# A change to a kernel

A Trainium2 kernel in raw Bass. Each change is traced through the code before it is run; then its result is given, and at the end why.

## The inputs

The reference program's inputs, by name, type and shape:

~~~text
x: float32 [64, 32, 512]
itok_Bx16_0_63: int32 [64, 16]
itok_B_207_1644: int32 [64]
itok_B_0_7: int32 [64]
itok_B_0_23: int32 [64]
itok_B_4_50: int32 [64]
L0_cond_Wq: float32 [4096, 512]
L0_cond_Wk: float32 [1024, 512]
L0_cond_Wv: float32 [1024, 512]
L0_cond_Wo: float32 [512, 4096]
L0_cond_q_norm_w: float32 [128]
L0_cond_k_norm_w: float32 [128]
L0_cond_k_cache: float32 [64, 32, 8, 128]
L0_cond_v_cache: float32 [64, 32, 8, 128]
L1_cond_W: float32 [512, 512]
L1_cond_Wr: float32 [8, 512]
L1_cond_A: float32 [8, 16, 512]
L1_cond_B: float32 [8, 512, 16]
L2_cond_W: float32 [512, 512]
L2_cond_b: float32 [512]
L2_cond_lora_As: float32 [32, 512, 16]
L2_cond_lora_Bs: float32 [32, 16, 512]
L3_cond_A: float32 [64, 512, 16]
L3_cond_B: float32 [64, 16, 512]
~~~

## The kernel

This version passes the check below. Parts that the changes do not touch are left out, as marked.

~~~python
from contextlib import ExitStack
import numpy as np
import concourse.bass as bass
from concourse import mybir
from concourse.alu_op_type import AluOpType as ALU
ACT = mybir.ActivationFunctionType
AX = mybir.AxisListType
F32 = mybir.dt.float32
F32R = mybir.dt.float32r
I32 = mybir.dt.int32
U32 = mybir.dt.uint32
P = 128
B, S, D = 64, 32, 512
DC = D // P
TOK = B * S
TB = P // S
NT = TOK // P
HQ, HK, HD = 32, 8, 128
REP = HQ // HK
NPP, PSIZE, PAGES = 16, 32, 64
# ... lines 21 to 23 left out
ROWS = REP * S
QUARTER = 4
# ... lines 26 to 41 left out
R2, LORA_SCALING = 16, 2.0
R3 = 16
ER = E * R1
LOWS = TB * R2
# ... lines 46 to 51 left out
def at_least(engine, sem, value):
    if not (isinstance(value, int) and value <= 0):
# ... lines 54 to 58 left out
def decoder(nc, x_t, x_rows, w_qkv, wo_t, q_norm_w, k_norm_w, inv_freq, k_pages, v_rows, block_table, seqlens,
            lang, slot2, slot3, w1_t, wr_a_t, b1_rows, w2_t, bias2, a2_rows, b2_rows, b3_rows, a3_rows, out):
    with ExitStack() as whole:
        def sem(name):
            return whole.enter_context(nc.semaphore(name))
        ident = whole.enter_context(nc.sbuf_tensor("ident", [P, P], F32))
# ... lines 65 to 75 left out
        with nc.Block() as block, ExitStack() as ctx:
            def sb(name, shape, dt=F32):
                return ctx.enter_context(nc.sbuf_tensor(name, shape, dt))
# ... lines 79 to 94 left out
            def load_keys(sp, b, par):
                sp.dma_start(k_t[:, par, NPP].rearrange("p g n -> p (g n)"),
                             k_dram[bass.ds(b, 1)].rearrange("b d n -> (b d) n")).then_inc(qk_in[par], 16)
                _, page = nc.values_load_multi_w_load_instructions(
                    pages[0:1, bass.ds(b * NPP, NPP)], engines=[mybir.EngineType.SP], min_val=0,
                    max_val=PAGES - 1, skip_runtime_bounds_check_because="the table names pages of the cache")
                for i in range(NPP):
                    sp.dma_start(k_t[:, par, i].rearrange("p g n -> p (g n)"),
                                 k_pages[bass.ds(page[i], 1)].rearrange("b d n -> (b d) n")).then_inc(qk_in[par], 16)
            def load_queries(sp, b, par):
                sp.dma_start(q_t[:, par].rearrange("p g n -> p (g n)"),
                             q_dram[bass.ds(b, 1)].rearrange("b d n -> (b d) n")).then_inc(qk_in[par], 16)
            def name_values(b, par):
                nc.gpsimd.tensor_add(v_row[:, par], page_row[:, bass.ds(b * KC, KC)],
                                     in_page_i[:, :].broadcast_to([P, KC])).then_inc(v_named, 1)
            def gather_values(pool, par, c):
                pool.indirect_dma_start(
                    out=v_c[:, par, c], out_offset=None, in_=v_rows[:, :],
                    in_offset=bass.IndirectOffsetOnAxis(ap=v_row[:, par, c:c + 1], axis=0)).then_inc(v_in[par], 16)
            raw = nc.alloc_sbuf_tensor_at("raw", [P, 2, TB * CH * S], F32, offset=q_start)
            place = [k_start]
            def after(name, shape, halves=""):
                at, n = place[0], int(np.prod(shape[1:])) * 4
                place[0] = at + n
                whole_one = nc.alloc_sbuf_tensor_at(name, shape, F32, offset=at)
                return (whole_one, nc.alloc_sbuf_tensor_at(halves, shape, F32R, offset=at)) if halves else whole_one
            wo_late, lo_late = after("wo_late", [P, HQ - WO_EARLY, D], "lo_late")
            o_hi_done, o_split = sem("o_hi_done"), sem("o_split")
            o_hi = nc.alloc_sbuf_tensor_at("o_hi", [P, 2, CH, P], F32R, offset=place[0])
            place[0] += 2 * CH * P * 4
            wr_a = after("wr_a", [P, DC, E + ER])
            b1, b1_lo = after("b1", [ER, D], "b1_lo")
# ... lines 127 to 133 stand in the diff
            o_lo = nc.alloc_sbuf_tensor_at("o_lo", [P, 2, CH, P], F32R, offset=place[0])
            place[0] += 2 * CH * P * 4
            assert place[0] <= v_start + KC * HK * HD * 4
            early_bytes = place[0] - q_start
            raw_in = [sem(f"raw_in{i}") for i in range(NCH)]
            x_rows_in, w_small_in = sem("x_rows_in"), sem("w_small_in")
            def load_chunk(sp, t, c):
                src = o_dram[bass.ds(t * TB, TB), :, c * CH * S:(c + 1) * CH * S]
                sp.dma_start(raw[:, c % 2].rearrange("p (b n) -> p b n", b=TB), src.rearrange("b d n -> d b n"))\
                    .then_inc(raw_in[c], 16)
            def split_upper(act, t, c):
                act.wait_ge(raw_in[c], 16 * t + 16)
                nc.scalar.activation(o_hi[:, c % 2].rearrange("p h (b s) -> p b h s", s=S),
                                     raw[:, c % 2].rearrange("p (b h s) -> p b h s", b=TB, s=S), ACT.Copy)\
                    .then_inc(o_hi_done, 1)
            def split_lower(dve, t, c):
                dve.wait_ge(o_hi_done, t * NCH + c + 1)
                nc.vector.tensor_tensor(o_lo[:, c % 2].rearrange("p h (b s) -> p b h s", s=S),
                                        raw[:, c % 2].rearrange("p (b h s) -> p b h s", b=TB, s=S),
                                        o_hi[:, c % 2].bitcast(F32).rearrange("p h (b s) -> p b h s", s=S),
                                        ALU.subtract).then_inc(o_split, 1)
            def load_x(sp, t):
                sp.dma_start(x1[:, :], x_rows[bass.ds(t * P, P), :]).then_inc(x_rows_in, 16)
# ... lines 157 to 168 left out
            projected, copied = project(nc, block, sem, ident, *tables, q_t, k_t, v_c, v_named, wo_early, wo_start, stored, loads, x_t, w_qkv, q_norm_w, k_norm_w,
                    inv_freq, block_table, seqlens, q_dram, k_dram, v_dram)
            own_summed, o_out = attend(nc, block, sem, projected, copied, ident, *tables, q_t, k_t, v_c, qk_in, v_in, v_named, wo_early, wo_in, lo_early, hi_early,
# ... lines 172 to 174 left out
            buffers = (raw, wo_late, lo_late, w1, w1_lo, o_hi, o_lo, o_split, wr_a, b1, b1_lo, bias, x1, up2, up2_lo, down2)
            finish(nc, block, sem, own_summed, o_out, ident, wo_early, wo_in, lo_early, hi_early, early_split, o_stored, buffers, q_start, early_bytes,
                   raw_in, x_rows_in, w_small_in, load_chunk, load_x, load_weights, split_upper, split_lower, lang, slot2, slot3, a2_rows, b2_rows, b3_rows, a3_rows, out)
def project(nc, block, sem, ident, seq_f, pages, page_row, in_page_i, key_index, q_t, k_t, v_c, v_named, wo_early, wo_start, stored, loads,
            x_t, w_qkv, q_norm_w, k_norm_w, inv_freq, block_table, seqlens, q_dram, k_dram, v_dram):
# ... lines 180 to 183 left out
    GROUPS = NT // QUARTER
    QKS = (NQ + NK) * NT
    assert KIND[0] == KIND[-1] == "v" and "v" not in KIND[1:-1]
    with ExitStack() as ctx:
        def sb(name, shape, dt=F32):
            return ctx.enter_context(nc.sbuf_tensor(name, shape, dt))
        def part(buffer, start, shape, dt=F32):
            names = " ".join(f"d{i}" for i in range(len(shape) - 1))
            sizes = {f"d{i}": n for i, n in enumerate(shape[1:])}
# ... lines 193 to 281 left out
        def stored_before(g):
            return 16 * sum(1 if KIND[i // GROUPS] == "v" else QUARTER * TB for i in range(g % 2, g, 2))
# ... lines 284 to 293 left out
        def _(sp):
            half = QUARTER * P // 2
            sp.dma_start(x_raw[:, 0, :, 0:half], x_t[0][:, :, 0:half]).then_inc(x_first, 16)
            for c in range(DC):
                sp.dma_start(w_raw[:, 0, c], w_qkv[ORDER[0]][:, c]).then_inc(w_first[c], 16)
            sp.dma_start(x_raw[:, 0, :, half:2 * half], x_t[0][:, :, half:2 * half]).then_inc(x_in[0], 16)
            sp.dma_start(x_raw[:, 1], x_t[1]).then_inc(x_in[1], 16)
# ... lines 301 to 306 left out
            for q in range(2, NT // QUARTER):
                sp.wait_ge(x_split, X_DONE[q - 2])
                sp.dma_start(x_raw[:, q % 2], x_t[q]).then_inc(x_in[q % 2], 16)
# ... lines 310 to 323 left out
            def store(s, g):
                buf, i = stage[:, g % 2], ORDER[s]
                last = (s * GROUPS + g + 1) * QUARTER
                if KIND[s] == "v":
                    sp.wait_ge(staged_v, v_before(last))
# ... lines 329 to 332 left out
                else:
                    to, at = (q_dram, i * HS * S) if KIND[s] == "q" else (k_dram, (i - NQ) * HS * S)
                    for t in range(QUARTER):
                        sp.wait_ge(staged_qk, qk_before(last - QUARTER + t + 1))
                        for a in range(TB):
                            dst = to[(g * QUARTER + t) * TB + a, :, at:at + HS * S].rearrange("(c e) n -> e c n", e=S)
# ... lines 339 to 347 left out
        def _(pool):
            nc.gpsimd.memset(ident[:, :], 0.0).then_inc(ident_done, 1)
            pool.wait_ge(ident_done, 1)
            nc.gpsimd.affine_select(out=ident[:, :], in_=ident[:, :], compare_op=ALU.not_equal, fill=1.0,
                                    base=0, pattern=[[-1, P]], channel_multiplier=1).then_inc(ident_done, 1)
            pool.wait_ge(ident_done, 2)
            for i in range(TB):
                nc.gpsimd.iota(in_page_i[PSIZE * i:PSIZE * (i + 1), :], [[0, 1]], base=0, channel_multiplier=1)\
                    .then_inc(iota_done, 1)
            pool.wait_ge(iota_done, TB)
            nc.gpsimd.iota(key_i[:, :], [[1, L]], base=0, channel_multiplier=0).then_inc(iota_done, 1)
            pool.wait_ge(iota_done, TB + 1)
# ... lines 360 to 408 left out
        def _(act):
            def upper(k):
# ... lines 411 to 415 left out
                nc.scalar.activation(x_hi[:, :, cols], x_raw[:, q % 2, :, raw], ACT.Copy).then_inc(x_hi_done, 1)
# ... lines 417 to 423 left out
            def stage_values(n):
                act.wait_ge(mm_done, n + 1)
                wait_stage(n)
                nc.scalar.activation(stage_of(n), acc_of(n)[:, :], ACT.Copy).then_inc(staged_v, 1)
# ... lines 428 to 433 left out
            def drain(n):
# ... lines 435 to 438 left out
                for h in range(HS):
                    last = nc.scalar.activation(normed[:, i, h], acc_of(n)[:, h * HD:(h + 1) * HD], ACT.Copy,
                                                scale=rstd[:, i, h:h + 1])
                last.then_inc(drained, 1)
            def square(n):
# ... lines 444 to 446 left out
                for h in range(HS):
                    last = nc.scalar.activation(squares[:, i, h], acc_of(n)[:, h * HD:(h + 1) * HD], ACT.Square,
                                                accum_out=sumsq[:, i, h:h + 1])
                last.then_inc(squared, 1)
            upper(0)
            for c in range(DC):
                act.wait_ge(w_first[c], 16)
                nc.scalar.activation(w_hi[:, 0, c], w_raw[:, 0, c], ACT.Copy).then_inc(w_hi_done, 1)
# ... lines 455 to 472 left out
        def _(dve):
# ... lines 474 to 478 left out
            def lower(k):
                cols, q, raw = piece(k)
                dve.wait_ge(x_hi_done, k + 1)
                nc.vector.tensor_tensor(x_lo[:, :, cols], x_raw[:, q % 2, :, raw], x_hi[:, :, cols].bitcast(F32),
                                        ALU.subtract).then_inc(x_split, 1)
            nc.vector.memset(eps[:, :], RMS_EPS)
            lower(0)
            for c in (0, 2):
                dve.wait_ge(w_hi_done, c + 1)
                nc.vector.tensor_tensor(w_lo[:, 0, c], w_raw[:, 0, c], w_hi[:, 0, c].bitcast(F32), ALU.subtract)\
# ... lines 489 to 491 left out
            dve.wait_ge(iota_done, TB + 2)
# ... lines 493 to 495 left out
            for i in range(TB):
                q = slice(PSIZE * i, PSIZE * (i + 1))
                last = nc.vector.tensor_scalar(pos[q, :], seq_f[q, i::TB], in_page[q, 0:1], None, ALU.add)
            link(last)
            link(nc.vector.tensor_tensor(angle, pos.unsqueeze(2).broadcast_to([P, NT, HALF]),
                                         freq.unsqueeze(1).broadcast_to([P, NT, HALF]), ALU.mult))
            link(nc.vector.tensor_scalar(turns, angle, 1.0 / TWO_PI, ROUND, ALU.mult, ALU.add))
            lower(4)
            link(nc.vector.tensor_scalar(turns, turns, ROUND, None, ALU.subtract))
            link(nc.vector.scalar_tensor_tensor(out=reduced, in0=turns, scalar=-TWO_PI_HI, in1=angle,
                                                op0=ALU.mult, op1=ALU.add))
            link(nc.vector.scalar_tensor_tensor(out=reduced, in0=turns, scalar=-TWO_PI_LO, in1=reduced,
                                                op0=ALU.mult, op1=ALU.add))
# ... lines 509 to 511 left out
            link(nc.vector.tensor_scalar(turns, reduced, TWO_PI / 4, -TWO_PI, ALU.is_gt, ALU.mult))
# ... lines 513 to 516 left out
            for i, norm in enumerate((norm_q, norm_k)):
                nc.vector.tensor_scalar(minus_norm[:, i], norm[:, HALF:HD], -1.0, None, ALU.mult).then_inc(minus_done, 1)
            for i in range(TB):
                q = slice(PSIZE * i, PSIZE * (i + 1))
                nc.vector.tensor_scalar(page_row[q, :].rearrange("p (b c) -> p b c", c=KC),
                                        pages[q, :].rearrange("p (b c i) -> p b c i", c=KC, i=TB)[:, :, :, i],
                                        float(PSIZE), None, ALU.mult)
# ... lines 524 to 526 left out
            for half in (slice(0, HALF), slice(HALF, HD)):
                nc.vector.tensor_tensor(straight["q"][:, :, half], cos, norm_q[:, half].unsqueeze(1).broadcast_to([P, NT, HALF]),
                                        ALU.mult).then_inc(straight_q_done, 1)
            dve.wait_ge(straight_q_done, 2)
            dve.wait_ge(crossed_q_done, 2)
            def go_straight(n):
# ... lines 533 to 537 left out
                nc.vector.tensor_tensor(part_s[:, i], normed[:, i],
                                        straight[kind(n)][:, t].unsqueeze(1).broadcast_to([P, HS, HD]),
                                        ALU.mult).then_inc(straight_done, 1)
            def cross(n):
# ... lines 542 to 544 left out
                for lo, hi in ((0, HALF), (HALF, 0)):
                    last = nc.vector.tensor_tensor(
                        part_c[:, i, :, lo:lo + HALF], normed[:, i, :, hi:hi + HALF],
                        cr[:, t, lo:lo + HALF].unsqueeze(1).broadcast_to([P, HS, HALF]), ALU.mult)
                last.then_inc(crossed_done, 1)
# ... lines 550 to 561 left out
            def turn(n):
# ... lines 563 to 568 left out
            for n in range(NT, TILES):
# ... lines 570 to 576 left out
                if is_qk(n - 4):
                    turn(n - 4)
        @block.tensor
        def _(pe):
            pe.wait_ge(ident_done, 2)
            def first_tile():
# ... lines 583 to 591 left out
                for c in range(DC):
                    last = pe.matmul(bank, x_hi[:, c, toks], w_lo[:, 0, c], start=False, stop=c == DC - 1)
                last.then_inc(mm_done, 1)
            def multiply(n):
# ... lines 596 to 605 left out
                for c in range(DC):
                    pe.matmul(bank, x_hi[:, c, toks], w_hi[:, s % 2, c], start=c == 0, stop=False)
                    pe.matmul(bank, x_hi[:, c, toks], w_lo[:, s % 2, c], start=False, stop=False)
                    last = pe.matmul(bank, x_lo[:, c, toks], w_hi[:, s % 2, c], start=False, stop=c == DC - 1)
                last.then_inc(mm_done, 1)
# ... lines 611 to 614 left out
def attend(nc, block, sem, projected, copied, ident, seq_f, pages, page_row, in_page_i, key_index, q_t, k_t, v_c, qk_in, v_in, v_named, wo_early,
# ... lines 616 to 621 left out
    QUAD = P // S
    QUADS = HK // QUAD
    SLOTS_P = QUAD
    LAG = 3
    OWN_AFTER = 6
    with ExitStack() as ctx:
        def sb(name, shape, dt=F32):
            return ctx.enter_context(nc.sbuf_tensor(name, shape, dt))
        def ps(name, shape):
            return ctx.enter_context(nc.psum_tensor(name, shape, F32))
# ... lines 632 to 634 left out
        own = sb("own", [P, 2, QUAD, S])
# ... lines 636 to 645 left out
        def own_of(n):
            return own[:, n // QUAD % 2].rearrange("p u s -> p (u s)")
# ... lines 648 to 652 left out
        own_turned = sem("own_weights_turned")
        own_out = sem("own_weights_out")
# ... lines 655 to 673 left out
        def _(sp):
            def load_v_own(b, par):
                at_least(sp, own_summed, b - 1)
                for a in range(QUAD):
                    src = v_dram[bass.ds(b * S, S), :].rearrange("s (q a d) -> s q a d", a=QUAD, d=HD)[:, :, a]
                    sp.dma_start(v_own[a * S:(a + 1) * S, par], src).then_inc(v_own_in[par], 16)
            def store(b, par):
                sp.wait_ge(o_out, b * QUAD + QUAD)
                sp.dma_start(o_dram[bass.ds(b, 1)].rearrange("b d n -> (b d) n"),
                             o_t[:, par].rearrange("p g n -> p (g n)")).then_inc(o_stored[par], 16)
            def emit(p):
                for par in range(2):
                    b = p * 2 + par
                    early = isinstance(b, int)
# ... lines 688 to 707 left out
            for par in range(2):
                sp.wait_ge(o_stored[par], 16 * TB // 2)
# ... lines 710 to 737 left out
        def _(act):
            def pt_evacuate(n, i):
                act.wait_ge(turned, n + 1)
                at_least(act, summed, n - 1)
                nc.scalar.activation(p_t[:, i].rearrange("p c n -> p (c n)"), pt[i][:, :], ACT.Copy).then_inc(pt_out, 1)
            def own_evacuate(quad):
                act.wait_ge(own_turned, quad + 1)
                at_least(act, own_summed, quad // QUADS)
                nc.scalar.activation(own_t[:, quad % QUADS], pt[0][:, 0:ROWS], ACT.Copy).then_inc(own_out, 1)
            def o_evacuate(b, bank):
# ... lines 748 to 751 left out
                nc.scalar.activation(to, o_banks[bank][:, 0:QUADS * ROWS].rearrange("p (q n) -> p q n", q=QUADS), ACT.Copy)\
# ... lines 753 to 780 left out
        def _(dve):
            def build_mask(b, par):
                nc.vector.tensor_scalar(mask[:, par, 0:L], key_index[:, :], seq_f[:, bass.ds(b, 1)], NEG,
                                        ALU.is_ge, ALU.mult).then_inc(masked_in, 1)
# ... lines 785 to 787 left out
            def normalise(j):
                inverse = inv_sum[:, j % 2:j % 2 + 1]
                nc.vector.tensor_scalar(own[:, j // QUAD % 2, j % QUAD], probs[:, j % SLOTS_P, L:KEYS], inverse, None, ALU.mult)\
                    .then_inc(normed, 1)
                nc.vector.tensor_scalar(probs[:, j % SLOTS_P, 0:L], probs[:, j % SLOTS_P, 0:L], inverse, None, ALU.mult)\
                    .then_inc(normed, 1)
            def emit(p, first):
# ... lines 795 to 799 left out
                for j in range(UNITS):
# ... lines 801 to 809 left out
                    if n >= 1:
                        if (n - 1) % QUAD == 0:
                            at_least(dve, own_turned, (n - 1) // QUAD - 1)
# ... lines 813 to 826 left out
        def _(pe):
            def score(n, p, j):
# ... lines 829 to 834 left out
                for columns, slots in ((slice(BANK - CUT * PSIZE, BANK), slice(0, CUT)),
                                       (slice(BANK, BANK - CUT * PSIZE + KEYS), slice(CUT, NPP + 1))):
                    last = pe.matmul(s_bank[:, columns].rearrange("p (s t) -> p s t", t=PSIZE), q_t[:, par, g],
                                     k_t[:, par, slots, g], start=True, stop=True)
                last.then_inc(scored, 1)
            def weigh_values(n):
# ... lines 841 to 846 left out
                for c in range(KC):
                    last = pe.matmul(o_of(n), v_c[:, par, c, g * HD:(g + 1) * HD], p_t[:, i, c], start=g < QUAD and c == 0,
                                     stop=False)
                last.then_inc(summed, 1)
# ... lines 851 to 853 left out
            def weigh_own(b):
                pe.wait_ge(v_own_in[b % 2], 16 * QUAD * (b // 2 + 1))
                pe.wait_ge(own_out, (b + 1) * QUADS)
                for q in range(QUADS):
                    for a in range(QUAD):
                        rows = slice(a * S, (a + 1) * S)
                        last = pe.matmul(o_of(q * QUAD + a), v_own[rows, b % 2, q], own_t[rows, q], start=False,
                                         stop=q == QUADS - 1)
                last.then_inc(own_summed, 1)
            def turn_own(quad):
                pe.wait_ge(pt_out, (quad * QUAD + OWN_AFTER - LAG - 1) + 1)
                pe.transpose(pt[0][:, 0:ROWS], own_of(quad * QUAD), ident[:, :]).then_inc(own_turned, 1)
            def turn(n):
# ... lines 867 to 871 left out
                if n % QUAD == 0:
                    at_least(pe, own_out, n // QUAD)
                for c in range(KC):
                    last = pe.transpose(pt[i][:, c * ROWS:(c + 1) * ROWS], probs[:, n % SLOTS_P, c * P:(c + 1) * P], ident[:, :])
                last.then_inc(turned, 1)
            def emit(p, first):
                for j in range(UNITS):
# ... lines 879 to 886 left out
                    if n >= 2:
                        turn(n - 2)
            def tail(p):
                n = p * UNITS
                weigh_values(n - 4)
                turn(n - 2)
                weigh_values(n - 3)
                turn(n - 1)
# ... lines 895 to 900 left out
def finish(nc, block, sem, own_summed, o_out, ident, wo_early, wo_in, lo_early, hi_early, early_split, o_stored, buffers, early_start, early_bytes,
           raw_in, x_rows_in, w_small_in, load_chunk, load_x, load_weights, split_upper, split_lower, lang, slot2, slot3, a2_rows, b2_rows, b3_rows, a3_rows, out):
    GATE_STEPS = 10
    assert R2 == R3
    with ExitStack() as ctx:
        def sb(name, shape, dt=F32):
            return ctx.enter_context(nc.sbuf_tensor(name, shape, dt))
        def ps(name, shape):
            return ctx.enter_context(nc.psum_tensor(name, shape, F32))
        raw, wo_late, lo_late, w1, w1_lo, o_hi, o_lo, o_split, wr_a, b1, b1_lo, bias, x1, up2, up2_lo, down2 = buffers
        assert nc.sbuf_base == early_start
        sb("early_buffers", [P, early_bytes // 4])
        hi_late = sb("hi_late", [P, HQ - HI_EARLY, D], F32R)
        w2_at = nc.sbuf_base
        w2 = sb("w2", [P, DC, D])
        w2_lo = nc.alloc_sbuf_tensor_at("w2_lo", [P, DC, D], F32R, offset=w2_at)
        w1_hi = sb("w1_hi", [P, DC, D], F32R)
        w2_hi = sb("w2_hi", [P, DC, D], F32R)
        ends = [o_start(nc) + i * D * 4 for i in range(4)]
        x = nc.alloc_sbuf_tensor_at("x", [P, D], F32, offset=ends[0])
        x_t = nc.alloc_sbuf_tensor_at("x_t", [P, DC, P], F32, offset=ends[1])
        xt_hi = nc.alloc_sbuf_tensor_at("xt_hi", [P, DC, P], F32R, offset=ends[2])
        xt_lo = nc.alloc_sbuf_tensor_at("xt_lo", [P, DC, P], F32R, offset=ends[3])
        low = sb("low", [P, ER])
        low_halves = sb("low_halves", [P, 2 * ER], F32R)
        low_t = sb("low_t", [P, 2, P], F32R)
        b1_hi = sb("b1_hi", [ER, D], F32R)
        up3_at = nc.sbuf_base
        up3 = sb("up3", [2 * LOWS, D])
        up3_lo = nc.alloc_sbuf_tensor_at("up3_lo", [2 * LOWS, D], F32R, offset=up3_at)
# ... lines 931 to 939 stand in the diff
        expert = sb("expert", [P, E])
        slots = sb("slots", [1, NT, 2, TB], I32)
        logits = sb("logits", [P, E])
        lang_bias = sb("lang_bias", [P, E])
        highest = sb("highest", [P, 1])
        top = sb("top", [P, E])
        top_i = sb("top_i", [P, E], U32)
        top_f = sb("top_f", [P, E])
        gap = sb("gap", [P, 1])
        ratio = sb("ratio", [P, 1])
        denom = sb("denom", [P, 1])
        gate = sb("gate", [P, 2])
        gates1 = sb("gates1", [P, E])
        gates = sb("gates", [P, E])
        assert nc.sbuf_base <= hi_start(nc)
        projs = [ps("proj0", [P, D]), None]
        turn = ps("turn", [P, D])
        wide = ps("wide", [P, D])
# ... lines 958 to 963 stand in the diff
        x1_done, x2_done, x2b_done, x3_done, x4_done = (sem(f"x{i}_done") for i in ("1", "2", "2b", "3", "4"))
        x_turned, xt_out = sem("x_turned"), sem("xt_out")
        slim_done, low_done, low_turned, low_out = sem("slim_done"), sem("low_done"), sem("low_turned"), sem("low_out")
        wide_done = sem("wide_done")
        w_hi_done, w_lo_done = sem("fixed_hi_done"), sem("fixed_lo_done")
        up_hi_done, up_split = [sem("up2_hi_done"), sem("up3_hi_done")], [sem("up2_split"), sem("up3_split")]
        low_step = sem("low_step")
        xt_hi_done, xt_lo_done = sem("xt_hi_done"), sem("xt_lo_done")
        gate_step, gap_done, ratio_done, gates_done = sem("gate_step"), sem("gap_done"), sem("ratio_done"), sem("gates_done")
        down_in, up_in = [sem("down2_in"), sem("down3_in")], [sem("up2_in"), sem("up3_in")]
        out_stored = sem("out_stored")
        LAYERS = 3
        WO_PIECE = 2
        FIRST_PIECE = HI_EARLY // WO_PIECE
        PIECES = range(FIRST_PIECE, HQ // WO_PIECE)
        POOL_PIECES = (FIRST_PIECE + 1, FIRST_PIECE + 5)
        CHUNK_AFTER = {FIRST_PIECE + 1: 2, FIRST_PIECE + 5: 3}
        def of_heads(early, late, h0, h1):
            return early[:, h0:h1] if h1 <= WO_EARLY else late[:, h0 - WO_EARLY:h1 - WO_EARLY]
        def low_width(layer):
            return (ER, LOWS, LOWS)[layer]
        def wo_raw(k):
            return of_heads(wo_early, wo_late, k * WO_PIECE, (k + 1) * WO_PIECE)
        def wo_lower(k):
            h0, h1 = k * WO_PIECE, (k + 1) * WO_PIECE
            return of_heads(lo_early, lo_late, h0, h1), wo_raw(k), hi_late[:, h0 - HI_EARLY:h1 - HI_EARLY].bitcast(F32)
        def split_before(pieces, k):
            return sum(i <= k for i in pieces)
        DVE_PIECES = [k for k in PIECES if k not in POOL_PIECES]
        @block.sync
        def _(sp):
            def follow_chunk(t, c):
                at_least(sp, o_split, t * NCH + c - 1)
                load_chunk(sp, t, c)
            def gather(t, i, wait):
                rows_d, rows_u = (a2_rows, b3_rows)[i], (b2_rows, a3_rows)[i]
                down, up = (down2, down3)[i], ups[i][0]
                _, slot = nc.values_load_multi_w_load_instructions(
                    slots[0:1, bass.ds(t, 1), i].rearrange("o t a -> o (t a)"), engines=[mybir.EngineType.SP],
                    min_val=0, max_val=rows_d.shape[0] - 1, skip_runtime_bounds_check_because="slots name adapters")
# ... lines 1004 to 1011 stand in the diff
            def store(t):
                sp.wait_ge(x4_done, t + 1)
                sp.dma_start(out[bass.ds(t * P, P), :], x[:, :]).then_inc(out_stored, 16)
            for i, ids in enumerate((slot2, slot3)):
                sp.dma_start(slots[0:1, :, i], ids.rearrange("(o t a) -> o t a", o=1, a=TB)).then_inc(slots_in, 16)
            sp.dma_start(lang_i[:, :], lang).then_inc(lang_in, 16)
            follow_chunk(0, 2)
            follow_chunk(0, 3)
            load_weights(sp, w2)
            sp.wait_ge(slots_in, 16 * 2)
            gather(0, 0, False)
            for par in range(2):
                sp.wait_ge(o_stored[par], 16 * (B // 2))
            follow_chunk(1, 0)
            gather(0, 1, False)
            for c in range(1, NCH - 1):
                follow_chunk(1, c)
# ... lines 1029 to 1047 left out
        def _(pool):
            pool.wait_ge(own_summed, B)
            nc.gpsimd.iota(expert_i[:, :], [[1, E]], base=0, channel_multiplier=0).then_inc(expert_set, 1)
            for own in (own2, own3):
                nc.gpsimd.memset(own[:, :, :], 0.0).then_inc(own_set, 1)
            pool.wait_ge(own_set, 2)
            for own, scale in ((own2, LORA_SCALING), (own3, 1.0)):
                for a in range(TB):
                    nc.gpsimd.memset(own[S * a:S * (a + 1), a, :], scale).then_inc(own_set, 1)
            pool.wait_ge(own_set, 2 + 2 * TB)
# ... lines 1058 to 1063 left out
            def add_bias(t):
                pool.wait_ge(x_turned, t * LAYERS + 2)
# ... lines 1066 to 1072 left out
                nc.gpsimd.tensor_sub(w1_lo[:, c], w1[:, c], w1_hi[:, c].bitcast(F32)).then_inc(w_lo_done, 1)
            pool.wait_ge(w_hi_done, 2)
            nc.gpsimd.tensor_sub(b1_lo[:, :], b1[:, :], b1_hi[:, :].bitcast(F32)).then_inc(w_lo_done, 1)
            pool.wait_ge(w_hi_done, 3)
            for c in range(DC):
                nc.gpsimd.tensor_sub(w2_lo[:, c], w2[:, c], w2_hi[:, c].bitcast(F32)).then_inc(w_lo_done, 1)
            pool.wait_ge(w_small_in, 16 * 5)
            with pool.Fori(0, NT) as t:
                lower_up(t, 0)
                lower_up(t, 1)
                add_bias(t)
        @block.scalar
        def _(act):
            def upper(t, c):
                at_least(act, chunk_done, t * NCH + c - 1)
                split_upper(act, t, c)
            def x_turn_out(t, layer):
                act.wait_ge(x_turned, t * LAYERS + layer + 1)
# ... lines 1091 to 1100 stand in the diff
                act.wait_ge(up_in[i], (t + 1) * 16 * 2 * TB)
                nc.scalar.activation(up_hi[:, :], up[:, :], ACT.Copy).then_inc(up_hi_done[i], 1)
            def chain(t, ahead, beyond):
                x_turn_out(t, 0)
# ... lines 1105 to 1122 stand in the diff
            for k in PIECES:
                if k * WO_PIECE == WO_EARLY:
                    act.wait_ge(wo_in, 16 * (WO_EARLY // HS + 1))
                h0 = k * WO_PIECE - HI_EARLY
                nc.scalar.activation(hi_late[:, h0:h0 + WO_PIECE], wo_raw(k), ACT.Copy).then_inc(wo_hi_done, 1)
                if k in CHUNK_AFTER:
                    upper(0, CHUNK_AFTER[k])
            act.wait_ge(w_small_in, 16 * 5)
            for par in range(2):
                act.wait_ge(o_stored[par], 16 * (B // 2))
            nc.scalar.activation(w1_hi[:, :, :], w1[:, :, :], ACT.Copy).then_inc(w_hi_done, 1)
            upper(1, 0)
# ... lines 1135 to 1140 stand in the diff
            chain(NT - 1, False, False)
        @block.vector
        def _(dve):
            def lower(t, c):
                split_lower(dve, t, c)
            def lower_x(t, layer):
# ... lines 1147 to 1158 stand in the diff
                nc.vector.tensor_tensor(x[:, :], wide[:, :], x[:, :], ALU.add).then_inc(x4_done, 1)
            def chain(t, par, before, ahead, beyond):
                links = [0]
                def link(ins):
                    links[0] += 1
                    ins.then_inc(gate_step, 1)
                    dve.wait_ge(gate_step, t * GATE_STEPS + links[0])
                if not before:
                    lower(t + 1, 0)
                dve.wait_ge(chunk_done, t * NCH + NCH)
                dve.wait_ge(x_rows_in, t * 16 + 16)
                nc.vector.tensor_tensor(x1[:, :], projs[par][:, :], x1[:, :], ALU.add).then_inc(x1_done, 1)
                if before:
                    result(t - 1)
                if ahead:
                    lower(t + 1, 1)
                link(nc.vector.tensor_scalar(lang_bias[:, :], expert[:, :], lang_f[:, bass.ds(t, 1)], LANG_BIAS,
                                             ALU.is_equal, ALU.mult))
                dve.wait_ge(slim_done, t * LAYERS + 1)
                link(nc.vector.tensor_tensor(logits[:, :], slim[:, 0:E], lang_bias[:, :], ALU.add))
                nc.vector.tensor_reduce(highest[:, :], logits[:, :], AX.X, ALU.max)
                link(nc.vector.max(top[:, :], logits[:, :]))
                nc.vector.tensor_tensor(gap[:, :], top[:, 1:2], highest[:, :], ALU.subtract).then_inc(gap_done, 1)
                link(nc.vector.max_index(top_i[:, :], top[:, :], logits[:, :]))
                link(nc.vector.tensor_copy(top_f[:, :], top_i[:, :]))
                lower_x(t, 0)
                dve.wait_ge(ratio_done, t + 1)
                link(nc.vector.tensor_scalar(denom[:, :], ratio[:, :], 1.0, 1.0 / MOE_SCALING, ALU.add, ALU.mult))
                link(nc.vector.reciprocal(gate[:, 0:1], denom[:, :]))
                link(nc.vector.tensor_tensor(gate[:, 1:2], gate[:, 0:1], ratio[:, :], ALU.mult))
                link(nc.vector.tensor_scalar(gates1[:, :], expert[:, :], top_f[:, 0:1], gate[:, 0:1], ALU.is_equal, ALU.mult))
                link(nc.vector.tensor_scalar(gates[:, :], expert[:, :], top_f[:, 1:2], gate[:, 1:2], ALU.is_equal, ALU.mult))
                assert links[0] == GATE_STEPS
                nc.vector.tensor_tensor(gates[:, :], gates[:, :], gates1[:, :], ALU.add).then_inc(gates_done, 1)
                dve.wait_ge(gates_done, t + 1)
# ... lines 1194 to 1210 stand in the diff
                dve.wait_ge(x2b_done, t + 1)
# ... lines 1212 to 1221 stand in the diff
                    low_half, whole_piece, high_half = wo_lower(k)
                    nc.vector.tensor_tensor(low_half, whole_piece, high_half, ALU.subtract).then_inc(wo_split, 1)
                if k in CHUNK_AFTER:
                    lower(0, CHUNK_AFTER[k])
            dve.wait_ge(expert_set, 1)
            dve.wait_ge(lang_in, 16)
# ... lines 1228 to 1234 stand in the diff
            with dve.Fori(0, (NT - 4) // 2) as p:
                chain(p * 2 + 1, 1, True, True, True)
                chain(p * 2 + 2, 0, True, True, True)
            chain(NT - 3, 1, True, True, True)
            chain(NT - 2, 0, True, True, False)
            chain(NT - 1, 1, True, False, False)
            result(NT - 1)
        HEAD_START = 4
        @block.tensor
        def _(pe):
            def heads(t, par, h0, h1):
                for h in range(h0, h1):
                    c, k = h // CH, t * NCH + h // CH
                    if h % CH == 0:
                        pe.wait_ge(o_split, k + 1)
                    if isinstance(t, int) and t == 0:
                        if h == 0:
                            pe.wait_ge(early_split, HI_EARLY)
# ... lines 1253 to 1263 left out
                    last = pe.matmul(projs[par][:, :], o_lo[:, c % 2, i], upper, start=False, stop=h == HQ - 1)
                    if i == CH - 1:
                        last.then_inc(chunk_done, 1)
            def chain(t, par, ahead, beyond):
                at = [HEAD_START]
                def fill(n):
                    for h in range(at[0], at[0] + n):
                        if h < HQ and ahead:
                            heads(t + 1, 1 - par, h, h + 1)
                        elif h >= HQ and beyond:
                            heads(t + 2, par, h - HQ, h - HQ + 1)
                    at[0] += n
                for layer, (residual, done) in enumerate(((x1, x1_done), (x, x2_done), (x, x3_done))):
                    pe.wait_ge(done, t + 1)
                    for c in range(DC):
                        last = pe.transpose(turn[:, c * P:(c + 1) * P], residual[:, c * P:(c + 1) * P], ident[:, :])
                    last.then_inc(x_turned, 1)
                    fill((3, 2, 2)[layer])
                    pe.wait_ge(xt_out, t * LAYERS + layer + 1)
                    if layer:
                        pe.wait_ge(down_in[layer - 1], (t + 1) * 16 * TB)
                    for c in range(DC):
# ... lines 1286 to 1292 stand in the diff
                        w_hi, w_lo = ((w1_hi, w1_lo), (w2_hi, w2_lo))[layer]
                        if layer == 0:
                            at_least(pe, x4_done, t)
                        if isinstance(t, int) and t == 0:
                            pe.wait_ge(w_lo_done, (DC, 2 * DC + 1)[layer])
                        pe.wait_ge(xt_hi_done, t * 2 + layer + 1)
                        for c in range(DC):
                            pe.matmul(wide[:, :], xt_hi[:, c], w_hi[:, c], start=c == 0, stop=False)
                            pe.matmul(wide[:, :], xt_hi[:, c], w_lo[:, c], start=False, stop=False)
                        fill((2, 1)[layer])
# ... lines 1303 to 1316 stand in the diff
                        pe.matmul(wide[:, :], low_t[:, 0], b1_lo[:, :], start=False, stop=False)
                        last = pe.matmul(wide[:, :], low_t[:, 1], b1_hi[:, :], start=False, stop=True)
                    else:
                        _, up_hi, up_lo = ups[layer - 1]
                        pe.wait_ge(up_split[layer - 1], t + 1)
                        pe.matmul(wide[:, :], low_t[:, 0], up_hi[:, :], start=layer == 2, stop=False)
                        last = pe.matmul(wide[:, :], low_t[:, 0], up_lo[:, :], start=False, stop=True)
                    last.then_inc(wide_done, 1)
                    fill((2, 2, 0)[layer])
                assert at[0] == HQ + HEAD_START
# ... lines 1327 to 1332 stand in the diff
                chain(p * 2 + 1, 1, True, True)
                chain(p * 2 + 2, 0, True, True)
            chain(NT - 3, 1, True, True)
            chain(NT - 2, 0, True, False)
            chain(NT - 1, 1, False, False)
def kernel(**inputs):
    import numpy as np
    import concourse.bacc as bacc
    from concourse.bass_utils import run_bass_kernel_spmd as run
    a = {k: np.asarray(v) for k, v in inputs.items()}
    def chunked(w):
        return w.T.reshape(DC, P, -1).transpose(1, 0, 2)
    x = a["x"].reshape(TOK, D)
    w = np.concatenate([a["L0_cond_Wq"], a["L0_cond_Wk"], a["L0_cond_Wv"]])
    exponent = np.arange(0, HD, 2, dtype=np.float32) / np.float32(HD)
    arrays = {
        "x_t": chunked(x).reshape(P, DC, 4, TOK // 4).transpose(2, 0, 1, 3),
        "x_rows": x,
# ... lines 1351 to 1367 left out
        "a2_rows": a["L2_cond_lora_As"].reshape(-1, DC, P, R2).transpose(0, 2, 1, 3).reshape(-1, P, DC * R2),
        "b2_rows": a["L2_cond_lora_Bs"],
        "b3_rows": a["L3_cond_B"].reshape(-1, R3, DC, P).transpose(0, 3, 2, 1).reshape(-1, P, DC * R3),
# ... lines 1371 to 1380 left out
~~~

## The check

Each version is built for the chip and then run in the instruction-level simulator with its race detector on. The run must end, and the outputs must be finite and agree with the reference within bounds. A version can fail by a data race, a semaphore race, a deadlock, NaN or inf, wrong values, a read of memory that it has not written, or a refusal by the build. The simulator fills memory that was never written with NaN and refuses most reads of bytes that still belong to an earlier tile.

## Change 1, to the kernel above

~~~diff
--- before.py
+++ after.py
@@ -127,7 +127,7 @@
             bias = after("bias", [P, D])
             x1 = after("x1", [P, D])
             up2, up2_lo = after("up2", [2 * LOWS, D], "up2_lo")
-            down2 = after("down2", [P, TB, DC, R2])
+            down2 = after("down2", [P, DC, TB, R2])
             assert place[0] <= v_start
             place = [v_start]
             w1, w1_lo = after("w1", [P, DC, D], "w1_lo")
@@ -931,9 +931,10 @@
         up2_hi = sb("up2_hi", [2 * LOWS, D], F32R)
         up3_hi = sb("up3_hi", [2 * LOWS, D], F32R)
         ups = ((up2, up2_hi, up2_lo), (up3, up3_hi, up3_lo))
-        down3 = sb("down3", [P, TB, DC, R3])
+        down3 = sb("down3", [P, DC, TB, R3])
         own2 = sb("own2", [P, TB, R2])
         own3 = sb("own3", [P, TB, R3])
+        slot_t = sb("slot_t", [LOWS, 2, P])
         lang_i = sb("lang_i", [P, NT], I32)
         lang_f = sb("lang_f", [P, NT])
         expert_i = sb("expert_i", [P, E], I32)
@@ -958,6 +959,7 @@
         slim = ps("slim", [P, D])
         projs[1] = ps("proj1", [P, D])
         slots_in, lang_in = sem("slots_in"), sem("lang_in")
+        own_turned, own_out = sem("own_slots_turned"), sem("own_slots_out")
         own_set, expert_set, lang_set = sem("own_set"), sem("expert_set"), sem("lang_set")
         wo_hi_done, wo_split, wo_split_pool = sem("wo_hi_done"), sem("wo_split"), sem("wo_split_pool")
         chunk_done = sem("chunk_done")
@@ -1004,8 +1006,8 @@
                 if wait:
                     sp.wait_ge(wide_done, (t - 1) * LAYERS + 2 + i)
                 for a in range(TB):
-                    sp.dma_start(down[:, a].rearrange("p c r -> p (c r)"),
-                                 rows_d[bass.ds(slot[a], 1)].rearrange("s p n -> (s p) n")).then_inc(down_in[i], 16)
+                    sp.dma_start(down[:, :, a],
+                                 rows_d[bass.ds(slot[a], 1)].rearrange("s p (c r) -> (s p) c r", r=R2)).then_inc(down_in[i], 16)
                     for first in (0, LOWS):
                         sp.dma_start(up[first + R2 * a:first + R2 * (a + 1), :],
                                      rows_u[bass.ds(slot[a], 1)].rearrange("s r n -> (s r) n")).then_inc(up_in[i], 16)
@@ -1091,10 +1093,9 @@
                 nc.scalar.activation(x_t[:, :, :].rearrange("p c n -> p (c n)"), turn[:, :], ACT.Copy).then_inc(xt_out, 1)
                 if layer < 2:
                     nc.scalar.activation(xt_hi[:, :, :].rearrange("p c n -> p (c n)"), turn[:, :], ACT.Copy).then_inc(xt_hi_done, 1)
-            def low_turn_out(t, layer):
-                n = 2 * low_width(layer)
-                act.wait_ge(low_turned, t * LAYERS + layer + 1)
-                nc.scalar.activation(low_t[:, :, :].rearrange("p i n -> p (i n)")[:, 0:n], turn[:, 0:n], ACT.Copy)\
+            def low_turn_out(t):
+                act.wait_ge(low_turned, t + 1)
+                nc.scalar.activation(low_t[:, :, :].rearrange("p i n -> p (i n)"), turn[:, 0:2 * ER], ACT.Copy)\
                     .then_inc(low_out, 1)
             def upper_up(t, i):
                 up, up_hi, _ = ups[i]
@@ -1105,18 +1106,16 @@
                 upper_up(t, 0)
                 act.wait_ge(gap_done, t + 1)
                 nc.scalar.activation(ratio[:, :], gap[:, :], ACT.Exp).then_inc(ratio_done, 1)
-                low_turn_out(t, 0)
+                low_turn_out(t)
                 upper_up(t, 1)
                 if ahead:
                     upper(t + 1, 2)
                 x_turn_out(t, 1)
                 if ahead:
                     upper(t + 1, 3)
-                low_turn_out(t, 1)
                 if beyond:
                     upper(t + 2, 0)
                 x_turn_out(t, 2)
-                low_turn_out(t, 2)
                 if beyond:
                     upper(t + 2, 1)
             act.wait_ge(wo_in, 16 * (WO_EARLY // HS))
@@ -1135,6 +1134,8 @@
             nc.scalar.activation(b1_hi[:, :], b1[:, :], ACT.Copy).then_inc(w_hi_done, 1)
             nc.scalar.activation(w2_hi[:, :, :], w2[:, :, :], ACT.Copy).then_inc(w_hi_done, 1)
             upper(1, 1)
+            act.wait_ge(own_turned, 2)
+            nc.scalar.activation(slot_t[:, :, :].rearrange("p i n -> p (i n)"), turn[0:LOWS, 0:2 * P], ACT.Copy).then_inc(own_out, 1)
             with act.Fori(0, NT - 2) as t:
                 chain(t, True, True)
             chain(NT - 2, True, False)
@@ -1147,12 +1148,21 @@
                 dve.wait_ge(xt_hi_done, t * 2 + layer + 1)
                 nc.vector.tensor_tensor(xt_lo[:, :, :], x_t[:, :, :], xt_hi[:, :, :].bitcast(F32), ALU.subtract)\
                     .then_inc(xt_lo_done, 1)
-            def halve_low(t, layer):
-                n, step = low_width(layer), t * 2 * LAYERS + 2 * layer
+            def halve_low(t):
+                n, step = ER, t * 2 * LAYERS
                 dve.wait_ge(low_step, step + 1)
                 nc.vector.tensor_copy(low_halves[:, 0:n], low[:, 0:n]).then_inc(low_step, 1)
                 dve.wait_ge(low_step, step + 2)
                 nc.vector.tensor_tensor(low_halves[:, n:2 * n], low[:, 0:n], low_halves[:, 0:n].bitcast(F32), ALU.subtract)\
+                    .then_inc(low_done, 1)
+            def slot_low(t, layer):
+                step = t * 2 * LAYERS + 2 * layer
+                dve.wait_ge(slim_done, t * LAYERS + layer + 1)
+                nc.vector.tensor_tensor(low[0:LOWS, 0:P], slim[0:LOWS, 0:P], slot_t[:, layer - 1], ALU.mult).then_inc(low_step, 1)
+                dve.wait_ge(low_step, step + 1)
+                nc.vector.tensor_copy(low_t[0:LOWS, 0], low[0:LOWS, 0:P]).then_inc(low_step, 1)
+                dve.wait_ge(low_step, step + 2)
+                nc.vector.tensor_tensor(low_t[LOWS:2 * LOWS, 0], low[0:LOWS, 0:P], low_t[0:LOWS, 0].bitcast(F32), ALU.subtract)\
                     .then_inc(low_done, 1)
             def result(t):
                 dve.wait_ge(wide_done, t * LAYERS + 3)
@@ -1194,17 +1204,14 @@
                 nc.vector.tensor_tensor(low[:, :].rearrange("p (e r) -> p e r", r=R1),
                                         slim[:, E:E + ER].rearrange("p (e r) -> p e r", r=R1),
                                         gates[:, :].unsqueeze(2).broadcast_to([P, E, R1]), ALU.mult).then_inc(low_step, 1)
-                halve_low(t, 0)
+                halve_low(t)
                 if ahead:
                     lower(t + 1, 2)
                 dve.wait_ge(wide_done, t * LAYERS + 1)
                 at_least(dve, out_stored, t * 16)
                 nc.vector.tensor_tensor(x[:, :], wide[:, :], x1[:, :], ALU.add).then_inc(x2_done, 1)
                 lower_x(t, 1)
-                dve.wait_ge(slim_done, t * LAYERS + 2)
-                nc.vector.tensor_tensor(low[:, 0:LOWS], slim[:, 0:LOWS], own2[:, :, :].rearrange("p a r -> p (a r)"),
-                                        ALU.mult).then_inc(low_step, 1)
-                halve_low(t, 1)
+                slot_low(t, 1)
                 if ahead:
                     lower(t + 1, 3)
                 dve.wait_ge(wide_done, t * LAYERS + 2)
@@ -1212,10 +1219,7 @@
                 nc.vector.tensor_tensor(x[:, :], wide[:, :], x[:, :], ALU.add).then_inc(x3_done, 1)
                 if beyond:
                     lower(t + 2, 0)
-                dve.wait_ge(slim_done, t * LAYERS + 3)
-                nc.vector.tensor_tensor(low[:, 0:LOWS], slim[:, 0:LOWS], own3[:, :, :].rearrange("p a r -> p (a r)"),
-                                        ALU.mult).then_inc(low_step, 1)
-                halve_low(t, 2)
+                slot_low(t, 2)
             for k in PIECES:
                 if k in DVE_PIECES:
                     dve.wait_ge(wo_hi_done, k - FIRST_PIECE + 1)
@@ -1228,7 +1232,7 @@
             nc.vector.tensor_copy(expert[:, :], expert_i[:, :]).then_inc(lang_set, 1)
             nc.vector.tensor_copy(lang_f[:, :], lang_i[:, :]).then_inc(lang_set, 1)
             dve.wait_ge(lang_set, 2)
-            dve.wait_ge(own_set, 2 + 2 * TB)
+            dve.wait_ge(own_out, 1)
             for par in range(2):
                 dve.wait_ge(o_stored[par], 16 * (B // 2))
             chain(0, 0, False, True, True)
@@ -1286,7 +1290,7 @@
                         if layer == 0:
                             last = pe.matmul(slim[:, 0:E + ER], x_t[:, c], wr_a[:, c], start=c == 0, stop=c == DC - 1)
                         else:
-                            last = pe.matmul(slim[:, 0:LOWS], x_t[:, c], (down2, down3)[layer - 1][:, :, c, :],
+                            last = pe.matmul(slim[0:LOWS, 0:P], (down2, down3)[layer - 1][:, c].rearrange("p a r -> p (a r)"), x_t[:, c],
                                              start=c == 0, stop=c == DC - 1)
                     last.then_inc(slim_done, 1)
                     if layer < 2:
@@ -1303,14 +1307,14 @@
                         pe.wait_ge(xt_lo_done, t * 2 + layer + 1)
                         for c in range(DC):
                             pe.matmul(wide[:, :], xt_lo[:, c], w_hi[:, c], start=False, stop=False)
-                    fill((2, 2, 4)[layer])
+                    fill((2, 5, 8)[layer])
                     pe.wait_ge(low_done, t * LAYERS + layer + 1)
-                    for i in range(2 * low_width(layer) // P):
-                        last = pe.transpose(turn[:, i * P:(i + 1) * P], low_halves[:, i * P:(i + 1) * P].bitcast(F32), ident[:, :])
-                    last.then_inc(low_turned, 1)
-                    fill((3, 3, 4)[layer])
-                    pe.wait_ge(low_out, t * LAYERS + layer + 1)
                     if layer == 0:
+                        for i in range(2):
+                            last = pe.transpose(turn[:, i * P:(i + 1) * P], low_halves[:, i * P:(i + 1) * P].bitcast(F32), ident[:, :])
+                        last.then_inc(low_turned, 1)
+                        fill(3)
+                        pe.wait_ge(low_out, t + 1)
                         if isinstance(t, int) and t == 0:
                             pe.wait_ge(w_lo_done, DC + 1)
                         pe.matmul(wide[:, :], low_t[:, 0], b1_hi[:, :], start=False, stop=False)
@@ -1327,6 +1331,11 @@
             heads(0, 0, 0, HQ)
             pe.wait_ge(o_out, B * TB)
             heads(1, 1, 0, HEAD_START)
+            pe.wait_ge(own_set, 2 + 2 * TB)
+            for i, own in enumerate((own2, own3)):
+                pe.transpose(turn[0:LOWS, i * P:(i + 1) * P], own[:, :, :].rearrange("p a r -> p (a r)"), ident[:, :])\
+                    .then_inc(own_turned, 1)
+            pe.wait_ge(own_out, 1)
             pe.wait_ge(w_small_in, 16 * 5)
             chain(0, 0, True, True)
             with pe.Fori(0, (NT - 4) // 2) as p:
~~~

### Trace

1. Hunks in order.
- `down2` and `down3` become [P, DC, TB, R], the same bytes as before.
- `slot_t` [64, 2, 128] is new in SBUF, 1024 B per partition.
- Semaphores `own_turned` and `own_out` are new, with their own name strings.
- `gather` writes `down[:, :, a]` from a source split as `(c r)`.
- ACT's `low_turn_out` now runs for layer 0 only and waits on `low_turned` at t + 1; its layer 1 and 2 calls go.
- ACT prologue: after `upper(1, 1)` it waits `own_turned` 2, copies `turn` to `slot_t`, increments `own_out`.
- DVE: `halve_low` is layer 0 only; `slot_low` writes `low` and `low_t` for layers 1 and 2; before `chain(0, ...)` the wait on `own_set` becomes `own_out` 1.
- PE: `slim` becomes [64, 128] in layers 1 and 2; the fills change; the low transpose is layer 0 only; the prologue gains two transposes into `turn` and a wait on `own_out`.

2. Shapes. LOWS = 4 * 16 = 64. `low_t[:, 0]` against `b1_hi` [ER, D], with two 128-column transposes, fits ER = 128. For layer 1, lhsT is `down2[:, c]` as [128, 64] and rhs is `x_t[:, c]` [128, 128], so the output is [64, 128], rows a*16 + r, columns tokens. The own matrix turned gives `slot_t` rows a*16 + r and columns tokens, so the product lines up. `low_t` rows 0-63 hold the high half and 64-127 the low half, which is the layout the old transpose gave against the `up` rows doubled by `for first in (0, LOWS)`. The values agree.

3. The gather. `down[:, :, a]` is [128, 4, 16] with partition in dim 0, and the source is (s p), c, r with sizes 128, 4, 16. The Trainium skill ("DMA: Bandwidth & Descriptors") objects to later dims that step partitions; none does here. `down_in` still gains 16 per slot, and PE's wait of (t+1) * 16 * 4 holds.

4. Operands of `slot_low`. The multiply has one PSUM input (`slim`) and one SBUF input. The subtract reads two SBUF inputs, both from partition 0, and writes at partition 64. The Vector engine page keeps separate start quadrants for inputs and output and treats a change only as holding an instruction. No refusal follows.

5. Counts. `low_step` per t: layer 0 adds 2 (product, copy), and each `slot_low` adds 2, giving 6 = 2 * LAYERS. For t = 0, layer 2 waits 5 and 6; for t = 1, layer 0 waits 7 and 8. `low_done` rises 3 per t, matching PE's t*3 + layer + 1. `low_turned` and `low_out` rise once per t, matching t + 1.

6. Is `low_t` overwritten while PE reads it? At layer 1 DVE has already waited `wide_done, t * LAYERS + 1`, so layer 0's reads are over. At layer 2 it has waited t*3 + 2. At layer 0 of t + 1 ACT waits `low_turned`, fired by PE transposes after layer 2's matmuls, and matmuls finish in program order per the TensorE page. `low` is rewritten in layers 1 and 2 only after those same `wide_done` values, and in layer 0 of t + 1 after `result(t)` has waited `wide_done` t*3 + 3, each later than the `low_done` of its last reader.

7. Bank `turn` with removed waits. Before layer 2's x transposes PE has waited `xt_out` t*3 + 2 and `xt_hi_done` t*2 + 2, so both ACT reads of layer 1 are over. Before the next t, `xt_out` t*3 + 3 covers the sole read of layer 2. That orders the bank.

8. Fills. x fills 7, middle fills 3, then 2 + 5 + 8 = 15, the layer 0 fill of 3, and the final 4 sum to 32 = HQ, so the assert holds. Heads reached at layer ends are 16, 26, 36, as before. With four chunks of 8 heads: layer 1's fill of 5 covers heads 19-23, so no new chunk is needed before `low_done`. Layer 2's fill of 8 covers 28-35 and needs `o_split` for chunk (t+2, 0). DVE issues `lower(t + 2, 0)` before `slot_low(t, 2)`, and ACT issues `upper(t + 2, 0)` before `x_turn_out(t, 2)`, needing only head 23 done. SP's loop is left out, but the old code also needed that chunk before layer 2's `wide_done`. No cycle in the steady chain.

9. Prologue on PE. The order is `heads(0, 0, 0, HQ)`, wait `o_out`, `heads(1, 1, 0, HEAD_START)`, wait `own_set` 10, two transposes incrementing `own_turned`, wait `own_out` 1. In `heads(1, 1, 0, 4)`, h = 0 gives k = NCH and, as `h % CH == 0`, `pe.wait_ge(o_split, k + 1)` asks for NCH + 1, that is 5.

10. Who raises `o_split` to 5? Only `split_lower` increments it, once per chunk. Tile 0 supplies 4; its chunks 2 and 3 are in the PIECES loop, while the site of chunks 0 and 1 is left out. The fifth is chunk (1, 0), whose printed call is in DVE's `chain(0, 0, False, True, True)` through `if not before: lower(t + 1, 0)`, its first action.

11. What stands before that call on DVE? After the PIECES loop come the two copies, `lang_set` 2, then the new `dve.wait_ge(own_out, 1)`, then `o_stored`, then the chain. Old and new lines of this stretch are all printed, and no `lower(1, 0)` sits above the wait.

12. Who raises `own_out`? In `finish` only ACT, after `act.wait_ge(own_turned, 2)`. `own_turned` is raised only by the two PE transposes, behind the heads of tile 1. ACT itself arrives freely: `upper(1, 0)` and `upper(1, 1)` need `chunk_done` 3 and 4, which `heads(0, ...)` gives, and SP's `follow_chunk(1, 1)` needs `o_split` 4.

13. The cycle: PE waits `o_split` >= 5 before transposing; DVE waits `own_out` >= 1 before making the fifth `o_split`; ACT waits `own_turned` >= 2 before `own_out`. The replaced wait was on `own_set`, which Pool raises without PE, so the old prologue had no such loop. Could an earlier site supply chunk (1, 0)? That would count the chunk twice with the chain's own call, shifting every later `o_split` wait of the passing code, so no.

14. Other places. The `slot_t` read precedes PE's next write of `turn` through PE's `own_out` wait. `own_set` reaches 2 + 8 = 10 from Pool alone. The growth of 1 KiB against `hi_start` cannot be summed from the printed lines. Nothing else fails earlier.

15. Weighing: data layout, counts and banks hold. The three-engine cycle in the prologue depends on no timing, so the forecast is a deadlock before the first chain begins.

Verdict before the run: it deadlocks (chance of passing: 3 in 100).

### Result

The version deadlocked.

~~~text
DeadlockException: Deadlock detected!
simulate(): machine quiescent with 36 timeline(s) still parked — deadlock:
  core 0 I-28013: parked on SemWait { wait: SyncWait { sync_type: semaphore, id: 111, ant_name: Some("o_split"), wait_mode: sem_ge_imm, wait_value: Some(5), wait_reg: None }, receive_overhead_ns: 0 }
  core 0 I-28298: parked on SemWait { wait: SyncWait { sync_type: semaphore, id: 196, ant_name: Some("up2_hi_done"), wait_mode: sem_ge_reg, wait_value: None, wait_reg: Some("Pool_tmp_28295") }, receive_overhead_ns: 35 }
  core 0 I-28338: parked on SemWait { wait: SyncWait { sync_type: semaphore, id: 173, ant_name: Some("own_slots_turned"), wait_mode: sem_ge_imm, wait_value: Some(2), wait_reg: None }, receive_overhead_ns: 8 }
  core 0 I-28467: parked on SemWait { wait: SyncWait { sync_type: semaphore, id: 174, ant_name: Some("own_slots_out"), wait_mode: sem_ge_imm, wait_value: Some(1), wait_reg: None }, receive_overhead_ns: 11 }
  core 0 I-29125: parked on SemWait { wait: SyncWait { sync_type: semaphore, id: 111, ant_name: Some("o_split"), wait_mode: sem_ge_imm, wait_value: Some(5), wait_reg: None }, receive_overhead_ns: 29 }
[cut]
~~~

## Trying a fix

Steps 9 to 13 already found this cycle. The message shows `o_split` awaited at 5, `own_slots_turned` at 2 and `own_slots_out` at 1. A repair must let PE raise `own_turned` before it waits for chunk (1, 0) in `heads(1, 1, 0, HEAD_START)`.

~~~diff
--- before.py
+++ after.py
@@ -1331,9 +1331,9 @@
             heads(0, 0, 0, HQ)
             pe.wait_ge(o_out, B * TB)
-            heads(1, 1, 0, HEAD_START)
             pe.wait_ge(own_set, 2 + 2 * TB)
             for i, own in enumerate((own2, own3)):
                 pe.transpose(turn[0:LOWS, i * P:(i + 1) * P], own[:, :, :].rearrange("p a r -> p (a r)"), ident[:, :])\
                     .then_inc(own_turned, 1)
+            heads(1, 1, 0, HEAD_START)
             pe.wait_ge(own_out, 1)
             pe.wait_ge(w_small_in, 16 * 5)
~~~

The two transposes then need only tile 0's heads, `o_out` and Pool's `own_set` at 10. ACT can fill `slot_t`, DVE passes `own_out` and makes the fifth `o_split`, and PE continues. The `own_out` wait still guards `turn` before the chain. No count or space total changes. The remaining risk is a race in the new `low_t` or `turn` traffic, or in the left-out lines, that the deadlock hid; the printed waits appear to cover it. Chance of passing: 88 in 100.

The patched version passed the check.

The pass confirms that the ring is gone; the patched version was not run on a chip. The patch cures the fault without dropping a wait, but `lower(1, 0)` and so tile 1's first heads still stand behind the copy to `slot_t`. The sentence "A repair must let PE raise `own_turned` before it waits for chunk (1, 0)", written before this patch, is too strong: moving DVE's `own_out` wait below `lower(t + 1, 0)`, to the first read of `slot_t`, would open the ring too.

## Why change 1 failed

The deciding rule comes from the code: a wait must not precede, on its engine, work that its own increment depends on. Before the change, DVE waited there for `own_set`, whose increments by Pool did not depend on tile 1's chunks. A chip would hang too (not run); the Trainium skill's "Debugging Trainium Hangs" lists an unsatisfiable set of semaphore waits as a cause.

The trace in hindsight. The forecast of a deadlock was right, and step 13 decided it.

Step 13 is false in "which Pool raises without PE". Pool first executes `pool.wait_ge(own_summed, B)`, and PE's `weigh_own` raises that. It closes no ring, because that PE work lies in `attend`, before the blocked heads.

Step 14 is false in "The `slot_t` read precedes PE's next write of `turn`". The ordered read is ACT's copy out of `turn`, which writes `slot_t`; DVE reads `slot_t` later, in `slot_low`.

Step 10 left the site of tile 0's chunks 0 and 1 open. The waits parked at 5 support that no fifth increment came. The unsummed space in step 14 is settled for this build, which reached simulation. The pass of the patched version agrees with the trace's finding that layout, counts and banks hold.

To carry over. When a prologue step is added that passes through several engines, follow each new wait back to its increment, and check that no instruction behind that wait on the same engine is needed first, here the `lower(1, 0)` that PE's heads need before the new transposes.
